# A change to a kernel

A Trainium2 kernel in raw Bass. Each change is traced through the code before it is run; then its result is given, and at the end why.

## The inputs

From the reference program:

~~~python
kernel_name = 'mk_conv_attn_hybrid_d2_conv_nchw256_r4_ddac19'
~~~

The reference program's inputs, by name, type and shape:

~~~text
x: float32 [4, 64, 56, 56]
L0_conv_w1c: float32 [32, 64]
L0_conv_b1c: float32 [32]
L0_conv_w2c: float32 [32, 64]
L0_conv_b2c: float32 [32]
L0_conv_w3c: float32 [64, 64]
L0_conv_b3c: float32 [64]
L0_conv_bn1_g: float32 [32]
L0_conv_bn1_b: float32 [32]
L0_conv_bn1_m: float32 [32]
L0_conv_bn1_v: float32 [32]
L0_conv_cw1: float32 [32, 32]
L0_conv_bn2_g: float32 [32]
L0_conv_bn2_b: float32 [32]
L0_conv_bn2_m: float32 [32]
L0_conv_bn2_v: float32 [32]
L0_conv_cw2: float32 [8, 32]
L0_conv_cw2_b: float32 [8]
L1_attn_att_w: float32 [192]
L1_attn_z_w: float32 [64, 128]
L1_attn_z_b: float32 [64]
L1_attn_r_w: float32 [64, 128]
L1_attn_r_b: float32 [64]
L1_attn_f_w: float32 [64, 128]
L1_attn_f_b: float32 [64]
L1_ffn_Wg: float32 [64, 8]
L1_ffn_bg: float32 [8]
L1_ffn_W1: float32 [8, 64, 256]
L1_ffn_b1: float32 [8, 256]
L1_ffn_W2: float32 [8, 256, 64]
L1_ffn_b2: float32 [8, 64]
~~~

## The kernel

This version passes the check below. Parts that the changes do not touch are left out, as marked.

~~~python
from contextlib import ExitStack
import numpy as np
import concourse.bass as bass
from concourse import mybir
F32 = mybir.dt.float32
F16 = mybir.dt.float16
ALU = mybir.AluOpType
ACT = mybir.ActivationFunctionType
AX = mybir.AxisListType
B, C, H, W = 4, 64, 56, 56
PIX = H * W
PAIRS = B // 2
# ... lines 13 to 15 left out
NH, SP = 8, 8
NQ = 4
ROWS = 8
CH = ROWS * W
NCH = H // ROWS
STEPS = 2 * K
# ... lines 22 to 25 left out
BANK = 512
# ... lines 27 to 30 left out
    at, out = 0, {}
# ... lines 32 to 42 left out
def conv_prepare(nc, x, consts, tok_c, cst, tok, x1, x2p, x3st, x3_dram, x3_sent):
    with ExitStack() as ctx:
        def sb(name, shape, dt=F32):
            return ctx.enter_context(nc.sbuf_tensor(name, shape, dt))
        def sem(name):
            return ctx.enter_context(nc.semaphore(name))
# ... lines 49 to 77 left out
        def vec(name):
            a = CONV_COLS["vec"][0] + VEC[name]
            return cst[:, a:a + 1]
        def mat(name, i=0, n=128):
            a = CONV_COLS[name][0] + i * n
            return cst[:, a:a + n]
        with nc.Block() as block:
# ... lines 85 to 104 left out
            def _(v):
                n = [0]
                def link(ins):
                    n[0] += 1
                    ins.then_inc(dve, 1)
                    v.wait_ge(dve, n[0])
# ... lines 111 to 114 left out
                v.tensor_scalar(bnv[:, 1:2], vec("v2"), EPS, None, ALU.add).then_inc(var_ready, 1)
# ... lines 116 to 124 left out
                v.tensor_scalar(cwt[:, :], mat("cw1"), tmp[:, 1:2], None, ALU.mult).then_inc(bn_ready, 1)
                v.wait_ge(cw_turned, 1)
                v.tensor_copy(mat("cw1"), psx[:, 1, 0, 0:128]).then_inc(cw_copied, 1)
# ... lines 128 to 143 left out
                for t in range(PAIRS):
                    v.tensor_scalar(xn[:, t, :], xin[:, t, :], gm[:, t, 0:1], rstd[:, t:t + 1],
                                    ALU.subtract, ALU.mult).then_inc(xn_ready, 1)
# ... lines 147 to 161 left out
            def _(act):
# ... lines 163 to 165 left out
                for k in range(NCH):
# ... lines 167 to 173 left out
                    for s in range(2):
                        x3v = x3st[:, s, 0:PADDED].rearrange("p (r c) -> p r c", c=WP)
                        act.activation(x3v[:, rows, PAD:PAD + W],
                                       ps[:, 2 + s, :].rearrange("p (r c) -> p r c", c=W), ACT.Identity,
                                       bias=vec("b3b" if s else "b3a")).then_inc(evac_done, 1)
            @block.tensor
            def _(pe):
                pe.wait_ge(c_in, 16)
                pe.wait_ge(bn_ready, 1)
                pe.transpose(psx[:, 1, 0, 0:128], cwt[:, :], mat("ident")).then_inc(cw_turned, 1)
# ... lines 184 to 186 left out
                for k in range(NCH):
# ... lines 188 to 191 left out
                    for o, name, i in ((0, "w1", 0), (1, "w2", 0), (2, "w3", 0), (3, "w3", PAIRS)):
                        for t in range(PAIRS):
                            if k == 0 and o == 0:
                                pe.wait_ge(xn_ready, t + 1)
                            part = slice(64 * t, 64 * t + 64)
# ... lines 197 to 200 left out
def conv_main(nc, x, cst, front, win, x3_dram, x3_sent, conv_out, tres_in, last_in, early_added):
    with ExitStack() as ctx:
        def sb(name, shape, dt=F32):
            return ctx.enter_context(nc.sbuf_tensor(name, shape, dt))
        def psum(name, shape):
            return ctx.enter_context(nc.psum_tensor(name, shape, F32))
        def sem(name):
            return ctx.enter_context(nc.semaphore(name))
# ... lines 209 to 233 left out
        top_done = sem("cm_top_done")
# ... lines 235 to 250 left out
        LAST = STEPS - 1
# ... lines 252 to 254 left out
        def mat(name, n=128):
            a = CONV_COLS[name][0]
            return cst[:, a:a + n]
        def vec(name):
            a = CONV_COLS["vec"][0] + VEC[name]
            return cst[:, a:a + 1]
# ... lines 261 to 268 left out
        with nc.Block() as block:
# ... lines 270 to 302 left out
            def _(pool):
                def sub(s):
# ... lines 305 to 311 left out
                    pool.tensor_tensor(diff[:, s % ND, 0:n, :].rearrange("p n (r c) -> p n r c", c=W),
                                       a.rearrange("p n (r c) -> p n r c", c=W), b, ALU.subtract).then_inc(sub_done, 1)
                def shift(s):
                    c, k = divmod(s, STEPS)
                    if k == 0:
                        pool.wait_ge(top_done, 2 * c + 2)
                    pool.tensor_tensor(lg[:, s % RING, :], lg[:, s % RING, :], topb[:, :],
                                       ALU.subtract).then_inc(shift_done, 1)
# ... lines 320 to 330 left out
            def _(v):
# ... lines 332 to 343 left out
                def across(c, turn):
# ... lines 345 to 347 left out
                    v.tensor_tensor(topb[:, :] if turn else top[:, c % 2, :], ps_lg[:, 0:CH], top[:, c % 2, :],
                                    ALU.max).then_inc(top_done, 1)
                def product(s, hs):
# ... lines 351 to 361 left out
                    v.tensor_tensor(prod[:, hs, :, 0:CH].rearrange("p s (r c) -> p s r c", c=W),
                                    ev.rearrange("p s (r c) -> p s r c", c=W), wv, ALU.mult).then_inc(prod_done, 1)
                v.memset(hid[96:128, 1, :, :], 0.0).then_inc(lanes_done, 1)
                v.memset(rden_d[:, :, :], 0.0).then_inc(lanes_done, 1)
                for T in TURNS:
                    c = chunk_at(T, MUL_D)
                    if c is not None:
                        v.wait_ge(wide_out, c + 1)
                        v.tensor_tensor(cout[:, :, :], cout[:, :, :],
                                        rden[:, :].unsqueeze(1).broadcast_to([128, 2, CH]),
                                        ALU.mult).then_inc(out_done, 1)
# ... lines 373 to 387 left out
            def _(act):
# ... lines 389 to 392 left out
                def hidden(s):
# ... lines 394 to 397 left out
                    act.activation(hid[0:n, s % 2, :, :], ps_hid[0:n, :, 0:CH], ACT.Relu,
                                   bias=vec("t2")[0:n]).then_inc(hrelu_done, 1)
# ... lines 400 to 420 left out
                def place(c):
# ... lines 422 to 426 left out
                    for q in range(NQ):
                        part = slice(32 * q, 32 * q + 32)
# ... lines 429 to 455 left out
            def _(pe):
# ... lines 457 to 468 left out
                def logits(s):
# ... lines 470 to 473 left out
                    if k < 2 and c >= 1:
                        pe.wait_ge(top_done, 2 * (c - 1) + k + 1)
# ... lines 476 to 481 left out
                def rotate(c, turn):
                    pe.wait_ge(run_done, min(N, (c + 1) * STEPS + turn))
                    if turn == 1:
                        pe.wait_ge(top_done, 2 * c + 1)
# ... lines 486 to 521 left out
TT = 128
NT = -(-PIX // TT)
LAST = PIX - (NT - 1) * TT
GROUP = 4
NG = -(-NT // GROUP)
E, HID = 8, 256
# ... lines 528 to 534 stand in the diff
    ("w1", E * HID), ("w2", HT * C), ("b1", HT), ("b2", EP), ("wg", 2 * E), ("bg", 2 * E), ("rank", 2 * E),
    ("spread", 2 * EP * 128)])
TVEC = {n: i for i, n in enumerate(["keep", "one", "wa", "wb", "wc", "bz", "br", "bf"])}
def tokens_of_front(front):
    return front[:, 0:PAIRS * PIX].rearrange("p (t n) -> p t n", t=PAIRS)
def second_window(win):
    return win[:, 1, :, :].rearrange("p s n -> p (s n)")[:, 0:PAIRS * PIX].rearrange("p (t n) -> p t n", t=PAIRS)
def columns_of(k):
    return slice(k * CH, (k + 1) * CH) if isinstance(k, int) else bass.ds(k * CH, CH)
def tile_tokens(n):
    return TT if n < NT - 1 else LAST
def group_tiles(g):
    return range(GROUP * g, min(NT, GROUP * (g + 1)))
def attention(nc, tok, tres, xa, xhat, xT, xs, vh, vl, wa, attn, early_added, last_in, t1_dram, in_t, rden_dram):
    with ExitStack() as ctx:
        def sb(name, shape, dt=F32):
            return ctx.enter_context(nc.sbuf_tensor(name, shape, dt))
        def psum(name, shape):
# ... lines 553 to 561 stand in the diff
        DP, DN = 16, CH // 16
# ... lines 563 to 572 stand in the diff
        den = sb("at_den", [DP, DN])
        var = sb("at_var", [128, PAIRS, 2 * NT])
        rstd = sb("at_rstd", [128, PAIRS, 2 * NT])
        mhalf = sb("at_mhalf", [128, 2 * NT])
        flat = attn[:, :, :].rearrange("p b n -> p (b n)")
        sq = flat[:, 0:NT * 128].rearrange("p (n c) -> p n c", c=128)
        hi = [attn[:, B - PAIRS + t, :].bitcast(F16)[:, 0:PIX] for t in range(PAIRS)]
        lo = [attn[:, B - PAIRS + t, :].bitcast(F16)[:, PIX:2 * PIX] for t in range(PAIRS)]
        stage = flat[:, 0:2 * CH].rearrange("p (a n) -> p a n", a=2)
        moved_half = flat[:, 2 * CH:4 * CH].rearrange("p (a n) -> p a n", a=2)
        ps_s = psum("at_ps_s", [128, 2, 2, BANK])
        ps_m = psum("at_ps_m", [128, RB, BANK])
        ps_a = psum("at_ps_a", [128, BANK])
# ... lines 586 to 591 stand in the diff
        turned_out = sem("at_turned_out")
        squared = sem("at_squared")
        var_done = sem("at_var_done")
        mhalf_set = sem("at_mhalf_set")
# ... lines 596 to 603 left out
        spread = [sem(f"at_spread{b}") for b in range(B)]
        v_done = sem("at_v_done")
        vh_done = sem("at_vh_done")
        vl_done = sem("at_vl_done")
        rough_done = sem("at_rough_done")
        rough_max = sem("at_rough_max")
        top_done = sem("at_top_done")
        top_turned = sem("at_top_turned")
        top_half = sem("at_top_half")
        top_in = sem("at_top_in")
# ... lines 614 to 626 left out
        def mat(name, i=0, n=128):
            a = TOK_COLS[name][0] + i * n
            return tok[:, a:a + n]
        def vec(name):
            a = TOK_COLS["tvec"][0] + TVEC[name]
            return tok[:, a:a + 1]
        def tiles(s):
            return range(2 * s, min(NT, 2 * s + 2))
        def prob_of(s):
            return prob_last[:, :].unsqueeze(1) if s == SL - 1 else prob[:, s % NP, :, :]
# ... lines 637 to 649 stand in the diff
            return ps_m[:, g % 2, :] if t == 0 else ps_s[:, 0, g % 2, :]
        def back_bank(t, g):
            if t == 0:
                return ps_a if g % 2 else ps_m[:, RB - 1, :]
            return ps_s[:, 1, g % 2, :]
        def sum_rows(m):
            return slice(64, 128) if m % 2 == 0 else slice(0, 64)
# ... lines 657 to 663 left out
        with nc.Block() as block:
            @block.sync
            def _(sp):
# ... lines 667 to 670 left out
                def stack(t):
                    sp.wait_ge(stored[t], 16)
                    sp.wait_ge(split, NG + t)
                    for i in range(2):
                        part = slice(64 * i, 64 * i + 64)
                        sp.dma_start(xs[0:64, 2 * t + i, :], hi[t][part, :]).then_inc(spread[2 * t + i], 16)
# ... lines 677 to 684 stand in the diff
                        sp.dma_start(halves[:, a, :],
                                     stage[64 * a + C - 1:64 * a + C, n % 2, :]
                                     .rearrange("p (a n) -> p a n", n=DN)).then_inc(gathered, 16)
                    sp.dma_start(moved_half[sum_rows(m), n % 2, :],
# ... lines 689 to 694 left out
                    sp.dma_start(rden[:, :], rden_dram.broadcast_to([128, CH])).then_inc(rden_in, 16)
                stack(0)
                for i in range(B * NCH):
                    if i >= 2:
                        denominators(*divmod(i - 2, NCH), i - 2)
                    maxima(*divmod(i, NCH))
                    if i == 0:
                        stack(1)
                    if i == (B - 1) * NCH:
                        sp.wait_ge(score_done, 2 * NCH * SL)
# ... lines 705 to 711 stand in the diff
                pool.memset(mhalf[:, :], -0.5).then_inc(mhalf_set, 1)
                pool.wait_ge(mhalf_set, 1)
                for t in range(PAIRS):
                    for g in range(NG):
                        w = group_rows(g)
                        rows = slice(2 * GROUP * g, min(2 * NT, 2 * GROUP * (g + 1)))
# ... lines 718 to 720 left out
                def finish(m, k, n, par):
                    at = attn[sum_rows(m), 2 * (m // 2) + 1, columns_of(k)]
# ... lines 723 to 728 left out
                    pool.tensor_tensor(at, at, rden[sum_rows(m), :], ALU.mult).then_inc(divided, 1)
# ... lines 730 to 734 left out
            def _(pe):
                def turn(t, g):
# ... lines 737 to 742 left out
                    for n in group_tiles(g):
                        w = tile_tokens(n)
                        ins = pe.matmul(turn_bank(t, g)[0:w, (n % GROUP) * 128:(n % GROUP) * 128 + 128],
                                        tres[:, t, n * TT:n * TT + w], mat("centre"), start=True, stop=True)
                    ins.then_inc(turned, 1)
                def turn_back(t, g):
# ... lines 749 to 752 left out
                        pe.wait_ge(back_out, t * NG + g - 1)
                    for n in group_tiles(g):
                        w = tile_tokens(n)
                        ins = pe.transpose(back_bank(t, g)[:, (n % GROUP) * TT:(n % GROUP) * TT + w],
# ... lines 757 to 776 stand in the diff
                        pe.wait_ge(exp_done, n * SL + s - 1)
                    t = tiles(s)[a]
                    w = tile_tokens(t)
                    for h, half in enumerate((vh, vl)):
                        ins = pe.matmul(ps_s[0:w, (s + par) % 2, a, 0:CH], xs[:, m, t * TT:t * TT + w],
                                        half[:, m, columns_of(k)], start=(h == 0), stop=(h == 1))
                    if a == len(tiles(s)) - 1:
                        ins.then_inc(score_done, 1)
                def sums(m, n, s, a):
# ... lines 786 to 793 left out
                    ins = pe.matmul(ps_a[64 * a:64 * a + 64, 0:CH], xT[:, m // 2, t, 64 * i:64 * i + 64],
                                    prob_of(s)[:, a, :], start=(t < 2), stop=(t >= NT - 2), tile_position=(0, 64 * a))
                    if a == len(tiles(s)) - 1:
                        ins.then_inc(sum_done, 1)
# ... lines 798 to 803 stand in the diff
                        turn_back(0, g - 2)
                pe.wait_ge(ready, 1)
                pe.wait_ge(back_out, NG)
                for k in range(NCH):
                    if k >= 4:
# ... lines 809 to 825 stand in the diff
                                    sums(m, i - 1, back, a)
                        elif attend and s == 1 and step != (0, 1):
                            for back in range(SL - LAG, SL):
# ... lines 829 to 842 stand in the diff
                            if s < NG:
                                turn(1, s)
                            if 0 <= s - BACK_AFTER < NG:
# ... lines 846 to 855 stand in the diff
                    for a in range(len(tiles(s))):
                        sums(B - 1, B * NCH - 1, s, a)
            @block.scalar
            def _(act):
                def query_half(b, k, u, bank):
# ... lines 861 to 867 stand in the diff
                    for s in range(SL):
                        if step != (0, 0):
                            n = i - 1
                            act.wait_ge(score_done, n * SL + s + 1)
                            if s == SL - 1 and step != (0, 1):
                                act.wait_ge(sum_done, n * SL)
                            elif NP <= s < SL - 1:
                                act.wait_ge(sum_done, n * SL + s - NP + 1)
                            elif s < NP and step != (0, 1):
                                act.wait_ge(sum_done, n * SL + s - NP)
                            a = len(tiles(s))
                            w = tile_tokens(tiles(s)[-1])
                            act.activation(prob_of(s)[0:w, 0:a, :], ps_s[0:w, (s + 1 - par) % 2, 0:a, 0:CH],
                                           ACT.Exp).then_inc(exp_done, 1)
                        else:
                            if s < NG:
                                turn_out(1, s)
                            if 0 <= s - BACK_AFTER < NG:
                                turn_back_out(1, s - BACK_AFTER)
                        if s == PROJECT_AT and b < B - 1:
                            query_half(b + 1, q, i + NCH, ps_m[:, PROJECT_BANK, 0:CH])
                    if step == (0, 0):
                        first_half(1)
# ... lines 891 to 901 left out
                def turn_back_out(t, g):
                    at = group_columns(g)
                    bank = back_bank(t, g)[:, 0:at.stop - at.start]
                    act.wait_ge(back, t * NG + g + 1)
                    act.copy(xhat[:, t, at], bank).then_inc(back_out, 1)
                    if t == 0:
                        act.activation(hi[t][:, at], bank, ACT.Identity, bias=vec("one"),
                                       scale=vec("keep")).then_inc(hi_done, 1)
                def first_half(t):
                    act.wait_ge(back_out, (t + 1) * NG)
                    act.activation(hi[t], xhat[:, t, :], ACT.Identity, bias=vec("one"),
                                   scale=vec("keep")).then_inc(hi_done, 1)
# ... lines 914 to 923 left out
            def _(v):
                n = [0]
                def link(ins):
                    n[0] += 1
                    ins.then_inc(chain, 1)
                    v.wait_ge(chain, n[0])
                def query_rest(b, k, u, bank):
                    v.wait_ge(vh_done, u + 1)
                    v.scalar_tensor_tensor(out=vl[:, b, columns_of(k)], in0=bank, scalar=vbias[:, :],
                                           in1=vh[:, b, columns_of(k)], op0=ALU.add,
                                           op1=ALU.subtract).then_inc(vl_done, 1)
# ... lines 935 to 943 left out
                def variance(t, g):
                    w = group_rows(g)
                    v.wait_ge(turned_out, t * NG + g + 1)
                    link(v.tensor_reduce(var[0:w, t, rows(g)], by_row(sq, g), AX.X, ALU.add))
                    v.tensor_scalar(var[0:w, t, rows(g)], var[0:w, t, rows(g)], 1.0 / C, EPS, ALU.mult,
                                    ALU.add).then_inc(var_done, 1)
                def normalize(t, g):
                    at = by_row(xT[:, t, :, :], g)
                    v.wait_ge(rstd_done, t * NG + g + 1)
                    v.tensor_tensor(at, at, rstd[0:group_rows(g), t, rows(g)].unsqueeze(2).broadcast_to(list(at.shape)),
                                    ALU.mult).then_inc(normed, 1)
                def lower(g):
                    at = group_columns(g)
                    v.wait_ge(hi_done, g + 1)
                    v.scalar_tensor_tensor(out=lo[0][:, at], in0=back_bank(0, g)[:, 0:at.stop - at.start],
                                           scalar=vec("keep"), in1=hi[0][:, at], op0=ALU.mult,
                                           op1=ALU.subtract).then_inc(split, 1)
                def second_half(t):
# ... lines 962 to 967 stand in the diff
                        v.memset(xT[:, t, 0:NT - 1, c], 1.0)
                        ins = v.memset(xT[0:LAST, t, NT - 1:NT, c], 1.0)
                    return ins
# ... lines 971 to 986 stand in the diff
                for t in range(PAIRS):
                    add(t)
                for g in range(NG + 3):
                    if g < NG:
                        variance(0, g)
                    if 1 <= g <= NG:
# ... lines 993 to 998 stand in the diff
                def block_out(n, par):
                    v.wait_ge(sum_done, n * SL + SL)
                    v.wait_ge(divided, n + 1)
                    v.tensor_copy(stage[:, par, :], ps_a[:, 0:CH]).then_inc(sums_out, 1)
                def invert(n):
                    v.wait_ge(gathered, (n + 1) * 32)
# ... lines 1005 to 1037 stand in the diff
                last = B * NCH - 1
                block_out(last, last % 2)
                invert(last)
def gates_and_experts(nc, tok, ffn_c, wa, xhat, xT, attn, tres, in_t, t1_dram, out):
    with ExitStack() as ctx:
        def sb(name, shape, dt=F32):
            return ctx.enter_context(nc.sbuf_tensor(name, shape, dt))
        def sem(name):
            return ctx.enter_context(nc.semaphore(name))
        R = NT * 2
# ... lines 1048 to 1067 left out
        part = sb("ge_part", [128, EP, CH])
# ... lines 1069 to 1124 left out
        def mat(name, i=0, n=128):
            cols, tile = (FFN_COLS, ffn) if name in FFN_COLS else (TOK_COLS, tok)
            a = cols[name][0] + i * n
            return tile[:, a:a + n]
        def vec(name):
            a = TOK_COLS["tvec"][0] + TVEC[name]
            return tok[:, a:a + 1]
# ... lines 1132 to 1149 left out
        with nc.Block() as block:
            @block.sync
            def _(sp):
# ... lines 1153 to 1160 left out
                def body(b, k, u, before):
                    sp.wait_ge(res_done, u + 1)
                    i = b % 2
                    sp.dma_start(bass.AP(tensor=out.tensor, offset=b * C * PIX + k * CH, ap=[[PIX, C], [1, CH]]),
                                 tres[64 * i:64 * i + 64, b // 2, columns_of(k)]).then_inc(sent, 16)
# ... lines 1166 to 1168 left out
            def _(pe):
                def gate_input(n):
# ... lines 1171 to 1173 left out
                    for i in range(2):
                        part = slice(64 * i, 64 * i + 64)
# ... lines 1176 to 1179 left out
                def gate_sums(n):
                    (t, k), j = divmod(n // 3, NCH), n % 3
                    pe.wait_ge(input_done, n + 1)
                    for i in range(2):
                        part = slice(64 * i, 64 * i + 64)
# ... lines 1185 to 1273 left out
                def body(b, k, u, before):
                    def hidden(j):
                        n = order(j // HP2)[j % HP2][0]
                        behind = len(hidden_banks(b, k))
                        if b == 0 and k == WIDE_AT and j < 4:
                            behind = 2
                        if before or j >= behind:
                            pe.wait_ge(gelu_done, u * HT + j - behind + 1)
                        for h, w in enumerate((w1h, w1l)):
                            ins = pe.matmul(ps[:, hidden_bank(b, k, j), 0:CH], w[:, n * 128:(n + 1) * 128],
                                            own16[b // 2][:, b % 2, columns_of(k)], start=(h == 0), stop=(h == 1))
                        ins.then_inc(h_done, 1)
                    if b % 2 == 0 and isinstance(k, int) and k == 0:
                        pe.wait_ge(stacked[b // 2], 64)
                    if b == 0 and k in (0, WIDE_AT):
                        pe.wait_ge(w_out, NG if k == 0 else 2 * NG)
                    size = 2 if narrow(b, k) else HP2
                    for first in range(0, HT, size):
                        group = range(first, first + size)
                        for j in group:
                            hidden(j)
                        if first % HP2 == 0 and first > 0:
                            weights(b, k, u, first // HP2 - 1)
                        elif first == 0 and before:
                            weights(*before, u - 1, EP - 1)
                        for j in group:
                            if j >= HP2:
                                outer(j - HP2, u, before)
                            elif before:
                                outer(HT - HP2 + j, u - 1, True)
                        if HP2 + 2 in group and before:
                            fold(before[0], u - 1)
                        if narrow(b, k):
                            for j in group:
                                aside(k, j)
# ... lines 1309 to 1322 left out
            def _(act):
# ... lines 1324 to 1331 left out
                def turn_out(t, g):
# ... lines 1333 to 1335 left out
                    bank = ps_n[0:w, g % 2, 0:128 * len(tiles)]
# ... lines 1337 to 1340 left out
                def turn_back_out(t, g):
                    at, n = tokens_of(g)
                    act.wait_ge(back, t * NG + g + 1)
                    act.copy(xhat[:, t, at:at + n], back_bank(t, g)[:, 0:n]).then_inc(back_out, 1)
                def first_half(t):
                    act.wait_ge(back_out, (t + 1) * NG)
                    act.copy(hi[t], xhat[:, t, :]).then_inc(hi_done, 1)
# ... lines 1348 to 1355 left out
                for i in range(NB):
# ... lines 1357 to 1362 left out
                    if i == 3:
                        act.wait_ge(ffn_in, 16)
                        act.copy(w1h[:, :], mat("w1", 0, E * HID)).then_inc(cast, 1)
                    if i == 4:
                        act.copy(spread16[:, :], mat("spread", 0, 2 * EP * 128)).then_inc(cast, 1)
# ... lines 1368 to 1386 left out
                def body(b, k, u, before):
                    for j in range(HT):
                        n = order(j // HP2)[j % HP2][0]
                        act.wait_ge(h_done, u * HT + j + 1)
                        if before or j >= NHB:
                            act.wait_ge(o_done, u * EP + j // HP2 - 1)
                        act.activation(hid[:, j % NHB, :], ps[:, hidden_bank(b, k, j), 0:CH], ACT.Gelu,
                                       bias=mat("b1", n, 1)).then_inc(gelu_done, 1)
                        if narrow(b, k):
                            aside(k, j)
# ... lines 1397 to 1399 left out
            def _(v):
                n_dve = [0]
                def link(ins):
                    n_dve[0] += 1
                    ins.then_inc(dve, 1)
                    v.wait_ge(dve, n_dve[0])
                def residual_of_gates(t, k):
# ... lines 1407 to 1414 left out
                    v.scalar_tensor_tensor(out=tres[:, t, at], in0=r, scalar=0.5, in1=tres[:, t, at],
                                           op0=ALU.mult, op1=ALU.add).then_inc(used, 1)
# ... lines 1417 to 1419 left out
                def variance(t, g):
                    w = group_rows(g)
                    v.wait_ge(turned_out, t * NG + g + 1)
                    link(v.tensor_reduce(var[0:w, rows_of(g)], by_row(sq[t], g), AX.X, ALU.add))
                    v.tensor_scalar(var[0:w, rows_of(g)], var[0:w, rows_of(g)], 1.0 / C, EPS, ALU.mult,
                                    ALU.add).then_inc(var_done, 1)
                def normalize(t, g):
                    at = by_row(xT[:, t, :, :], g)
                    v.wait_ge(rstd_done, t * NG + g + 1)
                    v.tensor_tensor(at, at, rstd[0:group_rows(g), rows_of(g)].unsqueeze(2).broadcast_to(list(at.shape)),
                                    ALU.mult).then_inc(normed, 1)
                def second_half(t):
                    v.wait_ge(hi_done, t + 1)
                    v.tensor_tensor(lo[t], xhat[:, t, :], hi[t], ALU.subtract).then_inc(split, 1)
                def biased(t):
                    v.wait_ge(logits_done, (t + 1) * NG)
                    for a, w in ((0, NT - 1), (NT - 1, NT)):
                        p = TT if a == 0 else LAST
                        bg = mat("bg", 0, 2 * E)[0:p].unsqueeze(1).broadcast_to([p, w - a, 2 * E])
                        ins = v.tensor_tensor(lg[0:p, 2 * a:2 * w, :].rearrange("p (n i) e -> p n (i e)", i=2),
# ... lines 1440 to 1455 left out
                def second_expert():
                    largest(1, eq[:, :, :])
                    v.tensor_tensor(best[:, 1, :], best[:, 1, :], best[:, 0, :], ALU.subtract).then_inc(diff_done, 1)
# ... lines 1459 to 1466 left out
                def weights_out(t, g):
                    at, n = tokens_of(g)
                    v.wait_ge(w_half, t * NG + g + 1)
                    v.tensor_tensor(wt[32:48, t, at:at + n], ps_n[0:16, g % 2, 0:n], wt[0:16, t, at:at + n],
                                    ALU.subtract).then_inc(w_out, 1)
# ... lines 1472 to 1474 left out
                for i in range(NB):
# ... lines 1476 to 1480 left out
                    if i == 5:
                        v.wait_ge(cast, 1)
                        v.tensor_tensor(w1l[:, :], mat("w1", 0, E * HID), w1h[:, :], ALU.subtract).then_inc(w1l_done, 1)
# ... lines 1484 to 1514 left out
                def body(b, k, u, before):
                    for ep in range(EP):
                        v.wait_ge(wide_done, u * EP + ep + 1)
                        if before or ep >= 1:
                            v.wait_ge(part_done, u * EP + ep)
                        v.tensor_copy(wide[:, :], ps_w[:, 0:CH]).then_inc(wide_out, 1)
                        v.wait_ge(o_done, u * EP + ep + 1)
                        v.wait_ge(wide_out, u * EP + ep + 1)
                        if ep == 1 and before:
                            residual(*before, u - 1)
                        if before:
                            v.wait_ge(sum_done, u * 3)
                        v.scalar_tensor_tensor(out=part[:, ep, :], in0=ps_o[:, ep % 2, 0:CH], scalar=mat("b2", ep, 1),
                                               in1=wide[:, :], op0=ALU.add,
                                               op1=ALU.mult).then_inc(part_done, 1)
                        if b == 0:
                            aside(k, ep)
# ... lines 1532 to 1539 left out
            def _(pool):
# ... lines 1541 to 1553 left out
                def body(b, k, u, before):
                    if b == 0 and k == 1:
                        root(1, NG - 1)
                    pool.wait_ge(part_done, u * EP + 2)
                    pool.tensor_tensor(total[:, 0, :], part[:, 0, :], part[:, 1, :], ALU.add).then_inc(sum_done, 1)
                    if b == 0 and k == 0:
                        root(1, 0)
                        root(1, 1)
                    pool.wait_ge(part_done, u * EP + 3)
                    pool.wait_ge(sum_done, u * 3 + 1)
                    pool.tensor_tensor(total[:, 0, :], total[:, 0, :], part[:, 2, :], ALU.add).then_inc(sum_done, 1)
                    if b == 0 and k == 0:
                        root(1, 2)
                        root(1, 3)
                    pool.wait_ge(part_done, u * EP + 4)
                    pool.wait_ge(sum_done, u * 3 + 2)
                    if before:
                        pool.wait_ge(total_done, u)
                    pool.tensor_tensor(total[:, 1, :], total[:, 0, :], part[:, 3, :], ALU.add).then_inc(sum_done, 1)
                    if b == 0 and k == 0:
                        root(1, 4)
                        root(1, 5)
                units(pool, body)
def token_constants(w):
# ... lines 1578 to 1582 left out
        at = cols[name][0] + i * a.shape[1]
# ... lines 1584 to 1586 left out
    drop = np.eye(C, dtype=f)
    drop[C - 1, :] = -1.0
    drop[C - 1, C - 1] = 0.0
    put("drop", np.tile(drop, (2, 2)))
# ... lines 1591 to 1621 left out
    v[:, TVEC["wa"]] = np.tile(a[:C], 2)
    v[:C, TVEC["wb"]] = a[C:2 * C]
    v[:, TVEC["wc"]] = np.tile(a[2 * C:], 2)
# ... lines 1625 to 1628 left out
def build(nc, x, conv_c, tok_c, ffn_c, out):
# ... lines 1630 to 1633 left out
    with ExitStack() as whole:
        def sb(name, shape):
            return whole.enter_context(nc.sbuf_tensor(name, shape, F32))
        def sems(name, n):
            return [whole.enter_context(nc.semaphore(f"{name}{i}")) for i in range(n)]
# ... lines 1639 to 1641 left out
        wa = sb("wa", [128, 3 * C])
# ... lines 1643 to 1648 left out
        with nc.sbuf_tensor("cst", [128, CONV_N], F32) as cst:
# ... lines 1650 to 1655 left out
        xhat = second_window(win)
        with nc.sbuf_tensor("attn", [128, B, PIX], F32) as attn:
            with nc.sbuf_tensor("vh", [128, B, PIX], F16) as vh, nc.sbuf_tensor("vl", [128, B, PIX], F16) as vl:
                xs = tres.rearrange("p t n -> p (t n)").bitcast(F16).rearrange("p (b n) -> p b n", b=B)
# ... lines 1660 to 1666 left out
        at = CONV_COLS[name][0] + i * a.shape[1]
# ... lines 1668 to 1723 left out
~~~

## The check

Each version is built for the chip and then run in the instruction-level simulator with its race detector on. The run must end, and the outputs must be finite and agree with the reference within bounds. A version can fail by a data race, a semaphore race, a deadlock, NaN or inf, wrong values, a read of memory that it has not written, or a refusal by the build. The simulator fills memory that was never written with NaN and refuses most reads of bytes that still belong to an earlier tile.

## Change 1, to the kernel above

~~~diff
--- before.py
+++ after.py
@@ -528,7 +528,6 @@
 HT = E * HID // 128
 EP = E // 2
 BACK = 13
-NORM = 112
 TOK_COLS, TOK_N = columns([
     ("ident", 128), ("centre", 128), ("drop", 128), ("wx", 3 * 128), ("wa", 3 * C), ("den", 128), ("fold", C), ("tvec", 12)])
 FFN_COLS, FFN_N = columns([
@@ -553,9 +552,10 @@
             return ctx.enter_context(nc.psum_tensor(name, shape, F32))
         def sem(name):
             return ctx.enter_context(nc.semaphore(name))
-        QT = CH // NORM
-        RO = QT * NCH
-        PER_SLOT = 3
+        QT = 4
+        MAXIMA = NT * NCH
+        LAST_ROUGH = 9
+        BLOCK_AT, INVERT_AT = 2, 4
         RB, TURN_BANK, PROJECT_BANK = 3, 1, 2
         BACK_AFTER = 3
         TURN_AT, PROJECT_AT = 10, 11
@@ -563,10 +563,11 @@
         NP = 3
         prob = sb("at_prob", [128, NP, 2, CH])
         prob_last = sb("at_prob_last", [128, CH])
-        mpart = sb("at_mpart", [NORM, QT, NCH])
-        mtop = sb("at_mtop", [NORM, QT])
-        mrow = sb("at_mrow", [QT, NORM], F16)
-        proj = sb("at_proj", [128, 2, 128])
+        mpart = sb("at_mpart", [TT, QT, NCH])
+        mtop = sb("at_mtop", [TT, QT])
+        mrow = sb("at_mrow", [QT, TT], F16)
+        proj = sb("at_proj", [128, 128])
+        proj16 = sb("at_proj16", [128, 2, 2, C], F16)
         vbias = sb("at_vbias", [128, 1])
         rden = sb("at_rden", [128, CH])
         halves = sb("at_halves", [DP, 2, DN])
@@ -586,6 +587,9 @@
         SL = (NT + 1) // 2
         LAG = 2
         folded = sem("at_folded")
+        proj_set = sem("at_proj_set")
+        proj_folded = sem("at_proj_folded")
+        proj_split = sem("at_proj_split")
         added = sem("at_added")
         stored = [sem(f"at_stored{t}") for t in range(PAIRS)]
         turned = sem("at_turned")
@@ -637,13 +641,21 @@
         def steps(eng, body):
             assert NCH % 2 == 1
             for b in range(B):
-                body(b, 0, b * NCH, b % 2)
-                body(b, 1, b * NCH + 1, (b + 1) % 2)
+                first = b * MAXIMA
+                two = (QT + QT - 1) * NCH
+                body(b, 0, b * NCH, b % 2, first)
+                body(b, 1, b * NCH + 1, (b + 1) % 2, first + QT * NCH)
                 with eng.Fori(0, (NCH - 3) // 2) as pair:
-                    body(b, pair * 2 + 2, pair * 2 + 2 + b * NCH, b % 2)
-                    body(b, pair * 2 + 3, pair * 2 + 3 + b * NCH, (b + 1) % 2)
-                body(b, NCH - 1, (b + 1) * NCH - 1, b % 2)
-            body(B, 0, B * NCH, B % 2)
+                    body(b, pair * 2 + 2, pair * 2 + 2 + b * NCH, b % 2, pair * two + (first + two))
+                    body(b, pair * 2 + 3, pair * 2 + 3 + b * NCH, (b + 1) % 2, pair * two + (first + two + QT * NCH))
+                body(b, NCH - 1, (b + 1) * NCH - 1, b % 2, first + MAXIMA - QT * NCH)
+            body(B, 0, B * NCH, B % 2, None)
+        def query_tiles(b, par):
+            return QT if (b + par) % 2 == 0 else QT - 1
+        def query_rows(q, a):
+            return LAST if isinstance(q, int) and q == NCH - 1 and a == QT - 1 else TT
+        def slot_of(e, b, par):
+            return min(LAST_ROUGH, e // (query_tiles(b, par) - 1))
         def before(b, q, n):
             return (b - 1, NCH + q - n) if isinstance(q, int) and q < n else (b, q - n)
         def turn_bank(t, g):
@@ -677,8 +689,12 @@
                         sp.dma_start(xs[64:128, 2 * t + i, :], lo[t][part, :]).then_inc(spread[2 * t + i], 16)
                 def maxima(b, q):
                     sp.wait_ge(top_half, q + (b * NCH + 1))
-                    sp.dma_start(vh[127:128, b, columns_of(q)].rearrange("p (a t) -> p a t", t=NORM),
-                                 mrow[:, :]).then_inc(top_in, 16)
+                    at = q * CH + C * (q % 2)
+                    whole = QT - 1 if q % 2 or q == NCH - 1 else QT
+                    sp.dma_start(vh[127:128, b, at:at + whole * TT].rearrange("p (a t) -> p a t", t=TT),
+                                 mrow[0:whole, :]).then_inc(top_in, 16)
+                    if q == NCH - 1:
+                        sp.dma_start(vh[127:128, b, PIX - LAST:PIX], mrow[whole:QT, 0:LAST]).then_inc(top_in, 16)
                 def denominators(m, k, n):
                     sp.wait_ge(sums_out, n + 1)
                     for a in range(2):
@@ -705,7 +721,7 @@
                         sp.dma_start(tres[:, 0, :], t1_dram[0]).then_inc(in_t[0], 16)
                 for i in range(B * NCH - 2, B * NCH):
                     denominators(*divmod(i, NCH), i)
-                sp.wait_ge(top_in, 16 * B * NCH)
+                sp.wait_ge(top_in, 16 * (B * NCH + B))
                 sp.wait_ge(rden_in, 16 * B * NCH)
             @block.gpsimd
             def _(pool):
@@ -757,20 +773,27 @@
                                            xT[0:w, t, n, :], mat("ident")[0:w, 0:w])
                     ins.then_inc(back, 1)
                 def project(b, k, bank):
-                    pe.matmul(bank, proj[:, b % 2, :], xhat[:, b // 2, columns_of(k)],
-                              start=True, stop=True).then_inc(v_done, 1)
-                def rough_scores(b, q, i, par, e):
+                    if b == 0:
+                        pe.matmul(bank, proj[:, :], xhat[:, 0, columns_of(k)],
+                                  start=True, stop=True).then_inc(v_done, 1)
+                        return
+                    for h in range(2):
+                        ins = pe.matmul(bank, proj16[:, h, :, :].rearrange("p d c -> p (d c)"), xs[:, b, columns_of(k)],
+                                        start=(h == 0), stop=(h == 1))
+                    ins.then_inc(v_done, 1)
+                def rough_scores(b, q, i, par, base, e):
                     a, kb = divmod(e, NCH)
                     begin = b == 0 and isinstance(q, int) and q == 0
                     if e >= RB:
-                        pe.wait_ge(rough_max, i * RO + e - RB + 1)
+                        pe.wait_ge(rough_max, base + (e - RB + 1))
                     elif e == TURN_BANK and not begin:
                         pe.wait_ge(top_half, i)
                     elif e == PROJECT_BANK and not begin and before(b, q, 1)[0] in range(B - 1):
                         pe.wait_ge(vl_done, i + NCH)
-                    start = q * CH + a * NORM
-                    queries = slice(start, start + NORM) if isinstance(q, int) else bass.ds(start, NORM)
-                    pe.matmul(ps_m[0:NORM, e % RB, 0:CH], vh[:, b, queries], xs[:, b, kb * CH:(kb + 1) * CH],
+                    start = q * CH + (a * TT + (0 if query_tiles(b, par) == QT else C))
+                    w = query_rows(q, a)
+                    queries = slice(start, start + w) if isinstance(q, int) else bass.ds(start, w)
+                    pe.matmul(ps_m[0:w, e % RB, 0:CH], vh[:, b, queries], xs[:, b, kb * CH:(kb + 1) * CH],
                               start=True, stop=True).then_inc(rough_done, 1)
                 def scores(m, k, n, par, s, a):
                     if a == 0 and s < SL - 1 and not (isinstance(n, int) and n == 0 and s < 2):
@@ -798,6 +821,10 @@
                 pe.matmul(ps_s[:, 0, 0, 0:3 * C], mat("drop"), mat("wa", 0, 3 * C), start=True, stop=True)
                 pe.matmul(ps_s[:, 0, 1, 0:1], mat("drop"), vec("wb"), start=True, stop=True).then_inc(folded, 1)
                 for g in range(NG + 2):
+                    if g == 2:
+                        pe.wait_ge(proj_set, 1)
+                        pe.matmul(ps_s[:, 1, 0, 0:C], mat("drop"), proj[:, 0:C], start=True,
+                                  stop=True).then_inc(proj_folded, 1)
                     if g < NG:
                         turn(0, g)
                     if g >= 2:
@@ -809,17 +836,18 @@
                         pe.wait_ge(vl_done, k - 3)
                     project(0, k, first_bank(k))
                 pe.wait_ge(vh_done, NCH)
-                def body(b, q, i, par):
+                def body(b, q, i, par, base):
                     step = (b, q) if isinstance(q, int) else None
                     m, k = before(b, q, 1)
                     late = before(b, q, 2)[0]
                     attend = step != (0, 0)
+                    ro = query_tiles(b, par) * NCH if b < B else 0
                     if step == (0, 1):
                         pe.wait_ge(back_out, PAIRS * NG)
                     if b < B and isinstance(q, int) and q == 0:
                         pe.wait_ge(spread[b], 32)
                     for s in range(SL):
-                        rough = [e for e in range(PER_SLOT * s, PER_SLOT * (s + 1)) if e < RO and b < B]
+                        rough = [e for e in range(ro) if slot_of(e, b, par) == s]
                         if attend and s >= LAG + 1 and (s % 2 == 1 or s == SL - 1):
                             for back in range(s - LAG - s % 2, s - LAG + 1):
                                 for a in range(len(tiles(back))):
@@ -829,14 +857,14 @@
                                 for a in range(len(tiles(back))):
                                     sums(late, i - 2, back, a)
                         if rough:
-                            rough_scores(b, q, i, par, rough[0])
+                            rough_scores(b, q, i, par, base, rough[0])
                         for a in range(2):
                             if attend and a < len(tiles(s)):
                                 if s == 0 and a == 0:
-                                    pe.wait_ge(top_in, i * 16)
+                                    pe.wait_ge(top_in, i * 16 + 16 * m)
                                 scores(m, k, i - 1, 1 - par, s, a)
                             if a + 1 < len(rough):
-                                rough_scores(b, q, i, par, rough[a + 1])
+                                rough_scores(b, q, i, par, base, rough[a + 1])
                         if not attend:
                             if s == 0:
                                 pe.wait_ge(vl_done, NCH)
@@ -846,10 +874,14 @@
                                 turn_back(1, s - BACK_AFTER)
                         if s == TURN_AT and b < B:
                             pe.wait_ge(top_done, i + 1)
-                            pe.transpose(ps_m[0:QT, TURN_BANK, 0:NORM], mtop[:, :],
-                                         mat("ident")[0:NORM, 0:NORM]).then_inc(top_turned, 1)
+                            pe.transpose(ps_m[0:ro // NCH, TURN_BANK, 0:TT], mtop[:, 0:ro // NCH],
+                                         mat("ident")).then_inc(top_turned, 1)
                         if s == PROJECT_AT and b < B - 1:
-                            pe.wait_ge(rough_max, i * RO + RO - 1)
+                            pe.wait_ge(rough_max, base + ro)
+                            if step == (0, 0):
+                                pe.wait_ge(proj_split, 1)
+                            if isinstance(q, int) and q == 0:
+                                pe.wait_ge(spread[b + 1], 32)
                             project(b + 1, q, ps_m[:, PROJECT_BANK, 0:CH])
                 steps(pe, body)
                 for s in range(SL - LAG, SL):
@@ -861,7 +893,7 @@
                     act.wait_ge(v_done, u + 1)
                     act.activation(vh[:, b, columns_of(k)], bank, ACT.Identity,
                                    bias=vbias[:, :]).then_inc(vh_done, 1)
-                def body(b, q, i, par):
+                def body(b, q, i, par, base):
                     step = (b, q) if isinstance(q, int) else None
                     if step == (0, 1):
                         act.wait_ge(ready, 2)
@@ -962,6 +994,12 @@
                     v.wait_ge(hi_done, NG + t)
                     v.scalar_tensor_tensor(out=lo[t], in0=xhat[:, t, :], scalar=vec("keep"), in1=hi[t],
                                            op0=ALU.mult, op1=ALU.subtract).then_inc(split, 1)
+                def split_projection():
+                    v.wait_ge(proj_folded, 1)
+                    both = ps_s[:, 1, 0, 0:C].unsqueeze(1).broadcast_to([128, 2, C])
+                    link(v.tensor_copy(proj16[:, 0, :, :], both))
+                    link(v.tensor_tensor(proj16[:, 1, :, :], both, proj16[:, 0, :, :], ALU.subtract))
+                    v.memset(proj16[:, :, 1, C - 1:C], 0.0).then_inc(proj_split, 1)
                 def ones(t):
                     v.wait_ge(back, (t + 1) * NG)
                     for c in (C - 1, 2 * C - 1):
@@ -971,16 +1009,14 @@
                 for t in range(PAIRS):
                     link(v.memset(xT[LAST:128, t, NT - 1, :], 0.0))
                 v.memset(prob_last[:, :], 0.0).then_inc(prob_zero, 1)
-                link(v.memset(proj[:, :, :], 0.0))
-                for i in range(2):
-                    part = slice(64 * i, 64 * i + 64)
-                    for d in range(2):
-                        ins = v.tensor_scalar(proj[part, i, 64 * d:64 * d + 64], mat("drop")[part, 0:64],
-                                              vec("wc")[part], None, ALU.mult)
+                v.memset(mpart[64:128, QT - 1, :], 0.0)
+                link(v.memset(proj[:, :], 0.0))
+                low = slice(0, 64)
+                for d in range(2):
+                    ins = v.tensor_scalar(proj[low, 64 * d:64 * d + 64], mat("drop")[low, 0:64],
+                                          vec("wc")[low], None, ALU.mult)
                 link(ins)
-                for i in range(2):
-                    part = slice(64 * i, 64 * i + 64)
-                    v.tensor_copy(proj[part, i, 63:64], vec("wa")[part])
+                v.tensor_copy(proj[low, 63:64], vec("wa")[low]).then_inc(proj_set, 1)
                 v.wait_ge(folded, 1)
                 v.tensor_copy(wa[:, :], ps_s[:, 0, 0, 0:3 * C])
                 v.tensor_copy(vbias[:, :], ps_s[:, 0, 1, 0:1]).then_inc(ready, 1)
@@ -993,6 +1029,8 @@
                         normalize(0, g - 1)
                     if g >= 3:
                         lower(g - 3)
+                    if g == 3:
+                        split_projection()
                 for k in range(NCH):
                     query_rest(0, k, k, first_bank(k))
                 ones(0)
@@ -1005,33 +1043,38 @@
                     v.tensor_tensor(den[:, :], halves[:, 0, :], halves[:, 1, :], ALU.add).then_inc(den_summed, 1)
                     v.wait_ge(den_summed, n + 1)
                     v.reciprocal(den[:, :], den[:, :]).then_inc(inverted, 1)
-                def body(b, q, i, par):
+                def body(b, q, i, par, base):
                     step = (b, q) if isinstance(q, int) else None
-                    for e in range(RO):
+                    count = query_tiles(b, par) if b < B else 0
+                    per = max(1, count - 1)
+                    block_at, invert_at = per * BLOCK_AT, per * INVERT_AT + 2
+                    for e in range(count * NCH if b < B else QT * NCH):
+                        a, kb = divmod(e, NCH)
                         if b < B:
-                            v.wait_ge(rough_done, i * RO + e + 1)
-                            v.tensor_reduce(mpart[:, e // NCH, e % NCH:e % NCH + 1], ps_m[0:NORM, e % RB, 0:CH],
+                            w = query_rows(q, a)
+                            v.wait_ge(rough_done, base + (e + 1))
+                            v.tensor_reduce(mpart[0:w, a, kb:kb + 1], ps_m[0:w, e % RB, 0:CH],
                                             AX.X, ALU.max).then_inc(rough_max, 1)
-                        if step == (0, 0) and e % PER_SLOT == PER_SLOT - 1:
-                            if e // PER_SLOT < NG:
-                                variance(1, e // PER_SLOT)
-                            if 1 <= e // PER_SLOT <= NG:
-                                normalize(1, e // PER_SLOT - 1)
-                        if e == PER_SLOT * LAG and step not in ((0, 0), (0, 1)):
+                        if step == (0, 0) and e % per == per - 1:
+                            if e // per < NG:
+                                variance(1, e // per)
+                            if 1 <= e // per <= NG:
+                                normalize(1, e // per - 1)
+                        if e == block_at and step not in ((0, 0), (0, 1)):
                             block_out(i - 2, par)
-                        if e == RO // 2 and step == (0, 1):
+                        if e == invert_at and step == (0, 1):
                             second_half(1)
-                        if e == RO // 2 and step not in ((0, 0), (0, 1)):
+                        if e == invert_at and step not in ((0, 0), (0, 1)):
                             invert(i - 2)
                     if step == (0, 0):
                         ones(1).then_inc(ready, 1)
                     if b < B:
-                        v.wait_ge(rough_max, i * RO + RO)
-                        v.tensor_reduce(mtop[:, :], mpart[:, :, :], AX.X, ALU.max).then_inc(top_done, 1)
+                        v.wait_ge(rough_max, base + count * NCH)
+                        v.tensor_reduce(mtop[:, 0:count], mpart[:, 0:count, :], AX.X, ALU.max).then_inc(top_done, 1)
                         v.wait_ge(top_turned, i + 1)
                         if step != (0, 0):
-                            v.wait_ge(top_in, i * 16)
-                        v.tensor_copy(mrow[:, :], ps_m[0:QT, TURN_BANK, 0:NORM]).then_inc(top_half, 1)
+                            v.wait_ge(top_in, i * 16 + 16 * b)
+                        v.tensor_copy(mrow[0:count, :], ps_m[0:count, TURN_BANK, 0:TT]).then_inc(top_half, 1)
                     if b < B - 1:
                         query_rest(b + 1, q, i + NCH, ps_m[:, PROJECT_BANK, 0:CH])
                 steps(v, body)
~~~

### Trace

1. Hunks in order:
   - `NORM` is removed. `QT = 4`, `MAXIMA`, `LAST_ROUGH`, `BLOCK_AT` and `INVERT_AT` are added.
   - `mpart`, `mtop` and `mrow` move to 128 query rows. `proj` is halved and `proj16` (F16) is new.
   - Three new semaphores: `proj_set`, `proj_folded`, `proj_split`.
   - `steps` passes a running `base`. `query_tiles`, `query_rows` and `slot_of` are new.
   - `maxima` writes `vh[127:128, ...]` with changed ranges, plus a second DMA at q = 6 on `top_in`. The final SP wait is changed.
   - `project` reads `proj16` and `xs` for b > 0. `rough_scores` uses 128-wide tiles.
   - PE start: a matmul into `ps_s[:, 1, 0, 0:C]`. PE body: new waits on `top_in`, `rough_max`, `proj_split` and `spread`.
   - ACT: signature only. DVE: `split_projection`, a memset of `mpart`, setup of `proj`, per-step counts, and a changed `top_in` wait.

2. Sizes. PIX = 3136, CH = 448, NCH = 7, NT = 25, LAST = 64, NG = 7, SL = 13, MAXIMA = 175. Even q has 4 tiles from q\*448; odd q has 3 from q\*448+64. So q=0 covers 0..512, q=1 512..896, q=2 896..1408, and q=6 2688..3136 with a last tile of 64. The 25 tiles cover every column once. `query_tiles` at b=1, q=0 has par=1, so b+par is even and gives 4. Bases are 0, 28, 49, ..., and 175-28=147 for q=6; `two`=49 matches one pair of steps. These close.

3. Slots. Even step: e//3 over 28 values, with e=27 in slot 9. Odd step: e//2 over 21, where the cap puts e=18, 19, 20 in slot 9. A slot has at most three, and the body issues `rough[0]`, `rough[1]`, `rough[2]`. Nothing is dropped. For b = B, `ro` is 0 and `base` None is not used in arithmetic.

4. PSUM reuse in `ps_m`. A matmul at e >= 3 waits `base + (e-2)`, the reduction that frees its bank. Step 10 waits `top_done`, which DVE raises after all `count * NCH` reductions, so the transpose into bank 1 is safe. The project at s=11 waits `base + ro`. Closed.

5. Does the folded projection collide in `ps_s[:, 1, 0]`? PE writes it at g=2 after `proj_set`. DVE reads it in `split_projection` at g=3, both reads under `link`. `turn_back(1, 0)` writes that bank at s=3 of step (0,0), after `pe.wait_ge(vl_done, NCH)`, which DVE raises later than the split. `first_bank` is left out. The projections wait `back_out` for NG groups. The wait in `turn_back` is left out too, but its group 6 needs `normalize(0, 6)`, which DVE reaches at g=7, after the split. No collision appears in the printed lines.

6. Is `proj16` right? `drop` tiled twice sends `proj[p]-proj[63]` to rows p and 64+p, and zero to rows 63 and 127, so the constant rows of `xs` add nothing. `v.memset(proj16[:, :, 1, C - 1:C], 0.0)` zeroes output row 127. The subtract has one PSUM input, within the Trainium skill's limit for VectorE in "PSUM". `proj_split` is waited at (0,0); the first read is at s=11 there.

7. Who fills `xs[:, b+1]`? `spread[1]` comes from `stack(0)`, before the SP loop. `spread[2]` and `spread[3]` come from `stack(1)` at SP i=0, whose `split` is raised in step (0,1). PE waits 32 on each at q=0 of batches 0, 1 and 2. No cycle results. The overwrite of `tres[:, 0, :]` waits `score_done` for two whole batches, later than those projections.

8. Stale rows of `mpart`: at q=6 rows 64..127 of tile 3 keep the maxima of q=4, and the first even step wrote all 128. They are finite, and only `mrow[whole:QT, 0:LAST]` is sent. Closed.

9. DVE interleaving: block_at is 6 on even steps and 4 on odd ones, both slot 2; `invert_at` is 14 or 10, slot 4 or 5. PE needs `sums_out` for its next sums only from s=3. At (0,0), e//per reaches 7 before the end, so `normalize(1, 6)` runs. No deadlock appears.

10. `top_in` counts. Each (b, q) adds 16, and q=6 adds a second 16. After batch 0 the total is 7\*16+16 = 128. SP ends on 16\*(28+4)=512, which is right. DVE waits `i * 16 + 16 * b`: at (1,0), i=7, b=1, that is 128, right; at (0,6), 96, right.

11. PE waits `pe.wait_ge(top_in, i * 16 + 16 * m)`, with m from `before(b, q, 1)`. At (0,1): i=1, m=0, 16, right. At (1,1): i=8, m=1, 144 = 8 chunks plus one extra, right. At (1,0): `before` gives (0, 6), so m=0 and i=7, and the wait is for 112. The total needed is 128. The same shortfall comes at (2,0), (3,0) and (4,0), the last waiting 496 of 512.

12. Is the missing 16 covered elsewhere? The scores of (0, 6) read `half[:, m, columns_of(k)]`, columns 2688..3136. The main DMA writes 2688..3072 of row 127 and the second writes 3072..3136. Both are issued back to back with no wait between. DVE's wait for 128 comes at the end of step (1,0), after these scores may have begun. PE's earlier waits there concern `spread`, rough banks and projections, not this DMA. Nothing covers it.

13. Which DMA meets 112? Before this chunk the count is 96, and both DMAs add to one semaphore. The Trainium skill in "DMA: Bandwidth & Descriptors" says DMAs are not ordered by sharing an issuer, and that two in flight on one semaphore can fill each other's count. So 112 can be met by the main DMA, by the tail DMA, or by parts of each. It is a wait that different increments can meet, and the read of `vh[127, 0, 2688:3136]` behind it also races with whichever is unfinished.

14. Weighing. The setup, projection, banks and counts close. The certain fault is the PE wait at q=0 of each later batch, 16 short. It first occurs at step (1,0), s=0. The ambiguous wait is met before the unordered read of `vh`, so a semaphore race is forecast ahead of the data race it also leaves; a report as a data race is the near alternative.

Verdict before the run: it fails with a semaphore race (chance of passing: 4 in 100).

### Result

The version failed with a semaphore race.

~~~text
SemaphoreRace: PE (I-7748) waits for semaphore $182 at_top_in >= 112, which can be met by SP (I-6205) (incremented it to 112) and also by SP (I-6206) (incremented it to 128): on hardware the wait may pass after either.
~~~

## Trying a fix

Step 11 found it: I-7748 is PE's step (1,0) wait, 7 * 16 + 16 * 0 = 112, while I-6205 and I-6206, likely the main and tail DMAs of (0, 6), end at 128. Every step needs `b` extras, not `m`.

~~~diff
--- before.py
+++ after.py
@@ -862,5 +862,5 @@
                             if attend and a < len(tiles(s)):
                                 if s == 0 and a == 0:
-                                    pe.wait_ge(top_in, i * 16 + 16 * m)
+                                    pe.wait_ge(top_in, i * 16 + 16 * b)
                                 scores(m, k, i - 1, 1 - par, s, a)
                             if a + 1 < len(rough):
~~~

At q = 0 the waits become 128, 256, 384 and 512, so both DMAs must land; elsewhere m equals b and nothing changes. Later `top_in` increments follow DVE's wait for the same count, except after 512, where none remain. Both DMAs need only `top_half` of the previous step, so no cycle appears. The remaining risk is a later race or wrong values in batches 1 to 3, which the first stop may have hidden. Chance of passing: 87 in 100.

The patched version passed the check.

The run confirms that `16 * b` is enough for the simulator; the patched version was not run on a chip. It cures the fault: the scores now wait for the tail DMA, whose 64 columns of row 127 they read. DVE's `i * 16 + 16 * b` and SP's final wait already counted the tails. The forecast's "need only `top_half`" is false: SP runs `denominators(*divmod(i - 2, NCH), i - 2)` first, which waits `sums_out`. That comes from `block_out` earlier in the same DVE step, so no cycle follows from this wait. Lines 689 to 694, inside `denominators`, are left out; that no wait there closes a cycle rests on the passing run.

## Why change 1 failed

A wait on a shared semaphore must count every increment that the data behind it needs, unless another wait or an explicit drain covers it. The message shows a wait that falls short: the tail DMA's increment, which it did not count, is ordered neither after the wait nor after the increments that the wait counted. The DMA page of the Trainium skill supports this: DMAs of one issuer are not ordered and can fill each other's count. Before the change each chunk sent one DMA, so `i * 16` was exact. By that page a chip could be harmed: PE could read `vh` before row 127 has landed (not run).

The trace in hindsight. The forecast was right. Steps 11 and 12 decided it, and step 13 supplies the rule. The later shortfalls recount too: 240 of 256 at (2, 0), 368 of 384 at (3, 0) and 496 of 512 at (4, 0); the run stopped at the first, so these were not shown by it. Step 5 rested partly on `first_bank` and the wait of `turn_back`, both left out; the patched version keeps those lines and passes the check. The data race on `vh` named in steps 13 and 14 is removed there by the same corrected wait.

To carry over. When a change gives some loop trips a second DMA on a shared semaphore, recompute each wait's threshold at every later trip, and first at the trip just after the extra one, where a consumer running one chunk behind still carries the previous batch's index.
